# Ordering of the Pool engine's constant set-up in a hand-synchronised adaLN attention and FFN block

A Trainium2 kernel in raw Bass, reviewed for correctness before it was run.

## The reference

~~~python
import numpy as np
import jax
import jax.numpy as jnp
def _softmax(x, axis=-1):
    return jax.nn.softmax(x, axis=axis)
def _gelu(x):
    return jax.nn.gelu(x, approximate=True)
def _silu(x):
    return jax.nn.silu(x)
def _sigmoid(x):
    return jax.nn.sigmoid(x)
def _layernorm(x, axis=-1, eps=1e-05):
    m = jnp.mean(x, axis=axis, keepdims=True)
    v = jnp.var(x, axis=axis, keepdims=True)
    return (x - m) / jnp.sqrt(v + eps)
def _scatter_add(tgt, idx, src, axis=0):
    return tgt.at[idx].add(src)
def _segment_sum(src, seg, n):
    return jax.ops.segment_sum(src, seg, n)
kernel_name = 'mk_adaln_d1_jaxref_r4_d89538'
def setup_inputs(seed: int=0):
    np.random.seed(seed)
    _w = jnp.asarray
    def _L0_attn_setup():
        import jax, jax.numpy as jnp
        import numpy as np
        D_MODEL = 256
        N_HEADS = 16
        HEAD_DIM = D_MODEL // N_HEADS
        D_FF = 1024
        WINDOW = 128
        LN_EPS = 1e-05
        NEG_INF = jnp.finfo(jnp.float32).min
        def layer_norm(x, w, b):
            mu = jnp.mean(x, axis=-1, keepdims=True)
            var = jnp.mean(jnp.square(x - mu), axis=-1, keepdims=True)
            return (x - mu) * jax.lax.rsqrt(var + LN_EPS) * w + b
        key = jax.random.key(seed)
        ks = jax.random.split(key, 12)
        B, L, D = (2, 512, D_MODEL)
        s = 1.0 / np.sqrt(D)
        inp = {'x': jax.random.normal(ks[0], (B, L, D), jnp.float32), 'Wq': jax.random.normal(ks[1], (D, D), jnp.float32) * s, 'bq': jnp.zeros((D,), jnp.float32), 'Wk': jax.random.normal(ks[2], (D, D), jnp.float32) * s, 'bk': jnp.zeros((D,), jnp.float32), 'Wv': jax.random.normal(ks[3], (D, D), jnp.float32) * s, 'bv': jnp.zeros((D,), jnp.float32), 'Wo': jax.random.normal(ks[4], (D, D), jnp.float32) * s, 'bo': jnp.zeros((D,), jnp.float32), 'W1': jax.random.normal(ks[5], (D, D_FF), jnp.float32) * s, 'b1': jnp.zeros((D_FF,), jnp.float32), 'W2': jax.random.normal(ks[6], (D_FF, D), jnp.float32) * (1.0 / np.sqrt(D_FF)), 'b2': jnp.zeros((D,), jnp.float32), 'ln1_w': jnp.ones((D,), jnp.float32), 'ln1_b': jnp.zeros((D,), jnp.float32), 'ln2_w': jnp.ones((D,), jnp.float32), 'ln2_b': jnp.zeros((D,), jnp.float32)}
        return inp
    _L0_attn_in = _L0_attn_setup()
    def _L0_ffn_setup():
        import jax, jax.numpy as jnp
        import numpy as np
        DIM = 256
        def _reference_tuple_inner(x, W_r, W_k, W_v, mu_r, mu_k):
            B, T, C = x.shape
            x_prev = jnp.concatenate([jnp.zeros((B, 1, C), x.dtype), x[:, :-1, :]], axis=1)
            xr = mu_r * x + (1.0 - mu_r) * x_prev
            xk = mu_k * x + (1.0 - mu_k) * x_prev
            r = jax.nn.sigmoid(jnp.einsum('btc,dc->btd', xr, W_r))
            k = jnp.einsum('btc,dc->btd', xk, W_k)
            k_act = jnp.square(jax.nn.relu(k))
            out = r * jnp.einsum('btc,dc->btd', k_act, W_v)
            new_state = x[:, -1, :]
            return (out, new_state)
        key = jax.random.key(seed)
        ks = jax.random.split(key, 6)
        B, T, C = (8, 512, DIM)
        x = jax.random.normal(ks[0], (B, T, C), dtype=jnp.float32)
        s = 1.0 / np.sqrt(C)
        W_r = jax.random.uniform(ks[1], (C, C), jnp.float32, -s, s)
        W_k = jax.random.uniform(ks[2], (C, C), jnp.float32, -s, s)
        W_v = jax.random.uniform(ks[3], (C, C), jnp.float32, -s, s)
        mu_r = jax.random.uniform(ks[4], (C,), jnp.float32)
        mu_k = jax.random.uniform(ks[5], (C,), jnp.float32)
        return {'x': x, 'W_r': W_r, 'W_k': W_k, 'W_v': W_v, 'mu_r': mu_r, 'mu_k': mu_k}
    _L0_ffn_in = _L0_ffn_setup()
    _L0_c = _w((lambda *s: np.random.randn(*s).astype(np.float32) * 0.05)(8, 256))
    _L0_wmod = _w((lambda *s: np.random.randn(*s).astype(np.float32) * 0.05)(256, 6 * 256) * 256 ** (-0.5))
    _d = {'L0_attn_x': _L0_attn_in['x'], 'L0_attn_Wq': _L0_attn_in['Wq'], 'L0_attn_bq': _L0_attn_in['bq'], 'L0_attn_Wk': _L0_attn_in['Wk'], 'L0_attn_bk': _L0_attn_in['bk'], 'L0_attn_Wv': _L0_attn_in['Wv'], 'L0_attn_bv': _L0_attn_in['bv'], 'L0_attn_Wo': _L0_attn_in['Wo'], 'L0_attn_bo': _L0_attn_in['bo'], 'L0_attn_W1': _L0_attn_in['W1'], 'L0_attn_b1': _L0_attn_in['b1'], 'L0_attn_W2': _L0_attn_in['W2'], 'L0_attn_b2': _L0_attn_in['b2'], 'L0_attn_ln1_w': _L0_attn_in['ln1_w'], 'L0_attn_ln1_b': _L0_attn_in['ln1_b'], 'L0_attn_ln2_w': _L0_attn_in['ln2_w'], 'L0_attn_ln2_b': _L0_attn_in['ln2_b'], 'L0_ffn_W_r': _L0_ffn_in['W_r'], 'L0_ffn_W_k': _L0_ffn_in['W_k'], 'L0_ffn_W_v': _L0_ffn_in['W_v'], 'L0_ffn_mu_r': _L0_ffn_in['mu_r'], 'L0_ffn_mu_k': _L0_ffn_in['mu_k'], 'L0_c': _L0_c, 'L0_wmod': _L0_wmod}
    _x0 = _d['L0_attn_x']
    _d['L0_attn_x'] = jax.random.normal(jax.random.fold_in(jax.random.key(seed), 1), (8, 512, 256), dtype=_x0.dtype)
    del _x0
    return _d
def reference(L0_attn_x, L0_attn_Wq, L0_attn_bq, L0_attn_Wk, L0_attn_bk, L0_attn_Wv, L0_attn_bv, L0_attn_Wo, L0_attn_bo, L0_attn_W1, L0_attn_b1, L0_attn_W2, L0_attn_b2, L0_attn_ln1_w, L0_attn_ln1_b, L0_attn_ln2_w, L0_attn_ln2_b, L0_ffn_W_r, L0_ffn_W_k, L0_ffn_W_v, L0_ffn_mu_r, L0_ffn_mu_k, L0_c, L0_wmod):
    def _L0_attn_ref(x, Wq, bq, Wk, bk, Wv, bv, Wo, bo, W1, b1, W2, b2, ln1_w, ln1_b, ln2_w, ln2_b):
        import jax, jax.numpy as jnp
        import numpy as np
        D_MODEL = 256
        N_HEADS = 16
        HEAD_DIM = D_MODEL // N_HEADS
        D_FF = 1024
        WINDOW = 128
        LN_EPS = 1e-05
        NEG_INF = jnp.finfo(jnp.float32).min
        def layer_norm(x, w, b):
            mu = jnp.mean(x, axis=-1, keepdims=True)
            var = jnp.mean(jnp.square(x - mu), axis=-1, keepdims=True)
            return (x - mu) * jax.lax.rsqrt(var + LN_EPS) * w + b
        B, L, D = x.shape
        i = jnp.arange(L)[:, None]
        j = jnp.arange(L)[None, :]
        band = (j > i) | (i - j > WINDOW)
        bias = jnp.where(band, NEG_INF, 0.0).astype(x.dtype)
        h = layer_norm(x, ln1_w, ln1_b)
        q = (h @ Wq + bq).reshape(B, L, N_HEADS, HEAD_DIM)
        k = (h @ Wk + bk).reshape(B, L, N_HEADS, HEAD_DIM)
        v = (h @ Wv + bv).reshape(B, L, N_HEADS, HEAD_DIM)
        scale = 1.0 / np.sqrt(HEAD_DIM)
        scores = jnp.einsum('blhd,bmhd->bhlm', q, k) * scale + bias
        attn = jax.nn.softmax(scores, axis=-1)
        ctx = jnp.einsum('bhlm,bmhd->blhd', attn, v).reshape(B, L, D)
        x = x + ctx @ Wo + bo
        h2 = layer_norm(x, ln2_w, ln2_b)
        x = x + jax.nn.gelu(h2 @ W1 + b1) @ W2 + b2
        return x
    def _L0_ffn_ref(x, W_r, W_k, W_v, mu_r, mu_k):
        import jax, jax.numpy as jnp
        import numpy as np
        DIM = 256
        def _reference_tuple_inner(x, W_r, W_k, W_v, mu_r, mu_k):
            B, T, C = x.shape
            x_prev = jnp.concatenate([jnp.zeros((B, 1, C), x.dtype), x[:, :-1, :]], axis=1)
            xr = mu_r * x + (1.0 - mu_r) * x_prev
            xk = mu_k * x + (1.0 - mu_k) * x_prev
            r = jax.nn.sigmoid(jnp.einsum('btc,dc->btd', xr, W_r))
            k = jnp.einsum('btc,dc->btd', xk, W_k)
            k_act = jnp.square(jax.nn.relu(k))
            out = r * jnp.einsum('btc,dc->btd', k_act, W_v)
            new_state = x[:, -1, :]
            return (out, new_state)
        return _reference_tuple_inner(x, W_r, W_k, W_v, mu_r, mu_k)[0]
    x = L0_attn_x
    mod = (_silu(L0_c) @ L0_wmod).reshape(L0_c.shape[0], 6, 1, -1)
    sa, ca, ga, sb, cb, gb = (mod[:, 0], mod[:, 1], mod[:, 2], mod[:, 3], mod[:, 4], mod[:, 5])
    ga = (2 * (ga >= 0) - 1) * jnp.maximum(jnp.abs(ga), 0.25)
    gb = (2 * (gb >= 0) - 1) * jnp.maximum(jnp.abs(gb), 0.25)
    h = _layernorm(x, axis=-1) * (1 + ca) + sa
    x = x + ga * _L0_attn_ref(h, L0_attn_Wq, L0_attn_bq, L0_attn_Wk, L0_attn_bk, L0_attn_Wv, L0_attn_bv, L0_attn_Wo, L0_attn_bo, L0_attn_W1, L0_attn_b1, L0_attn_W2, L0_attn_b2, L0_attn_ln1_w, L0_attn_ln1_b, L0_attn_ln2_w, L0_attn_ln2_b)
    h = _layernorm(x, axis=-1) * (1 + cb) + sb
    x = x + gb * _L0_ffn_ref(h, L0_ffn_W_r, L0_ffn_W_k, L0_ffn_W_v, L0_ffn_mu_r, L0_ffn_mu_k)
    return x
_drawn_inputs = setup_inputs
def setup_inputs(seed=0):
    import zlib
    import numpy as np
    out = dict(_drawn_inputs(seed))
    spreads = {'L0_attn_bq': (0.0, 0.8),
     'L0_attn_bk': (0.0, 2.0),
     'L0_attn_bv': (0.0, 0.374),
     'L0_attn_bo': (0.0, 0.284),
     'L0_attn_b1': (0.0, 0.51),
     'L0_attn_b2': (0.0, 0.307),
     'L0_attn_ln1_w': (1.0, 0.6),
     'L0_attn_ln1_b': (0.0, 0.282),
     'L0_attn_ln2_w': (1.0, 0.2),
     'L0_attn_ln2_b': (0.0, 0.493)}
    factors = {'L0_ffn_W_r': 8.0,
     'L0_ffn_W_k': 3.135,
     'L0_ffn_W_v': 2.859,
     'L0_ffn_mu_r': 8.0,
     'L0_ffn_mu_k': 5.168}
    for name, (base, spread) in spreads.items():
        noise = np.random.default_rng([zlib.crc32(name.encode()), seed]).standard_normal(out[name].shape)
        drawn = base * np.exp(spread * noise) if base else spread * noise
        out[name] = jnp.asarray(drawn.astype(out[name].dtype))
    for name, factor in factors.items():
        out[name] = (out[name] * factor).astype(out[name].dtype)
    return out
~~~

## The kernel before

This version failed with a data race:

~~~text
RaceCondition: Serialization hazard (Pool instruction with Q7 core 2 reading SBUF partitions 32-47 then Pool instruction with Q7 core 0 reading SBUF partitions 32-47): the earlier instruction is Pool instruction #10 and engine Pool is only synchronized with Pool instructions through #8 when the current instruction issues; two Q7 cores both reading, or both writing, the same 16 SBUF partitions at the same time can corrupt data and hang the Pool engine (seen on trn2 hardware). Make the Pool engine wait for the earlier instruction's completion before it issues the current one.
Earlier instruction:
I-10932 :  PL TensorScalarAffineSelect out=[dt.float32@ident_set:[[128, 128], [1, 128]]] in=[R[Pool_val_1065353216_10933], dt.float32@ident_set:[[128, 128], [1, 128]]] base=0 pattern=[[-1, 128]] channel_multiplier=1 compare_op=AluOpType.not_equal fill_value=nan  update:S[pool0]++1
Current instruction:
I-10936 :  PL TensorScalarAffineSelect out=[dt.bfloat16@later_set+1984:[[62, 32], [1, 62]]] in=[R[Pool_zero], dt.bfloat16@later_set+1984:[[62, 32], [1, 62]]] base=0 pattern=[[1, 31], [0, 2]] channel_multiplier=-1 compare_op=AluOpType.is_ge fill_value=nan  update:S[pool0]++1
~~~

Parts that the change does not touch are left out, as marked.

~~~python
from contextlib import ExitStack
import concourse.bass as bass
from concourse import mybir
F32 = mybir.dt.float32
F32R = mybir.dt.float32r
BF16 = mybir.dt.bfloat16
F16 = mybir.dt.float16
I16 = mybir.dt.int16
ALU = mybir.AluOpType
ACT = mybir.ActivationFunctionType
AX = mybir.AxisListType
P = 128
EPS = 1e-5
DMA = 16
def hold(eng, sem, value):
    if value > 0:
        eng.wait_ge(sem, value)
class Banks:
    def __init__(self, banks):
        self.banks, self.free, self.at = banks, [], {}
    def take(self, key, sem, value):
        n, k = len(self.free), len(self.banks)
# ... lines 23 to 25 left out
def adaln_block(nc, x, w_attn, w_ff1, w_ff2, w_mix, w_mod, c_t, cols, bo, b2, out):
    B, L, D = x.shape
    NT = L // P
    KC = D // P
    FF = w_ff1.shape[1]
    MF = FF // P
    HD = 16
    HQ = 4
    VW = 2 * HD + 1
    SCALE = float(HD) ** -0.5
    KW = 64
    QB = 32
    WIN = P + QB
    QW = 3 * KW
    PW = 7 * QW
    GW = 4 * KW
    SR, MR = 96, 100
    NU, NG = 2 * B, 8 * B
    ctx = ExitStack()
    with ctx:
        def sb(name, shape, dt=F32):
            return ctx.enter_context(nc.sbuf_tensor(name, shape, dt))
        def sem(name):
            return ctx.enter_context(nc.semaphore(name))
        scratch = nc.dram_tensor("mod_rows", (B, 4, D), F32, kind="Internal").ap()
        bias_rows = nc.dram_tensor("bias_rows", (1, 2 * D), F32, kind="Internal").ap()
# ... lines 52 to 110 left out
        quad = ctx.enter_context(nc.psum_tensor("quad", [P, HQ, 512], F32))
        psum = [quad[:, i, :] for i in range(HQ)] + [ctx.enter_context(nc.psum_tensor(f"bank{i}", [P, 512], F32)) for i in range(HQ, 8)]
# ... lines 113 to 141 left out
        s_rout, s_rin, s_hb, s_b2 = sem("row_out"), sem("row_in"), sem("hb"), sem("b2_s")
        s_pool, s_sct, s_half, s_silu, s_modm, s_mtop = (sem(n) for n in ("pool0", "sct_s", "half_s", "silu", "modm", "mtop"))
        s_bm, s_bq, s_cv, s_ro, s_row, s_pick, s_bk = (sem(n) for n in ("bm", "bq_s", "cv_s", "ro", "row_s", "pick_s", "bk"))
        s_wah, s_wal, s_gm, s_cm, s_b1m, s_gate, s_modt, s_b1 = (sem(n) for n in (
# ... lines 146 to 148 left out
        POOL_CONST, POOL_ONES = 10, 14
        LOW_V = (0, 3)
# ... lines 151 to 174 left out
        def _(e):
# ... lines 176 to 214 left out
            def maxima(u, qt):
# ... lines 216 to 219 left out
                e.wait_ge(s_kh, 2 * (u + 1))
                for qb in range(4):
                    q0 = qt * P + qb * QB
                    pad = max(P - q0, 0)
                    for j in range(HQ):
                        rows, dst = slice(2 * HD * j, 2 * HD * (j + 1)), quad[qb * QB:(qb + 1) * QB, j, :]
                        if pad:
                            e.matmul(dst[:, 0:2 * pad].rearrange("p (c a) -> p c a", a=2), qt_hi[rows, q0:q0 + QB],
# ... lines 228 to 231 left out
            def transposes_a(n):
                if not batch(n):
                    return
                if n == 0:
                    e.wait_ge(s_pool, POOL_CONST)
                for k in range(KC):
                    bank, free = ring_s.take(("tr1", n, k), s_atl, 2 * n + k + 1)
# ... lines 239 to 412 left out
            def setup_peak():
                e.wait_ge(s_sq, 2 * KC)
                e.wait_ge(s_pool, 1)
                for k in range(KC):
                    e.matmul(pn[:, :], ones, squares[:, k, :], start=(k == 0), stop=(k == KC - 1))
# ... lines 418 to 576 left out
        def _(e):
# ... lines 578 to 738 left out
            def load_ones():
                e.wait_ge(s_pool, POOL_ONES)
                for half in range(2):
                    for a, src in enumerate((one_even, one_odd)):
# ... lines 743 to 854 left out
        def _(e):
# ... lines 856 to 913 left out
            def maxima(u, qt):
                if not 0 <= u < NU:
                    return
                if u == 0 and qt == 0:
                    e.wait_ge(s_pool, POOL_CONST - 1)
                hold(e, s_mtt, u)
                e.wait_ge(s_mxm, 4 * u + qt + 1)
# ... lines 921 to 1104 left out
            def setup_pick():
                e.wait_ge(s_pool, POOL_CONST - 1)
                e.tensor_reduce(pick[:, :], ident[:, :].rearrange("p (j a d) -> p a j d", a=2, d=HD), AX.XY, ALU.add).then_inc(s_pick, 1)
            def setup_ones():
# ... lines 1109 to 1152 left out
                shift_x(b + 1)
                output(u - 5)
                low_p(gp)
                stats_h(b + 1)
                residual_a(u - 2)
                stats_b(u - 2)
                low_p(gp + 1)
                maxima(u + 1, 1)
                low_p(gp + 2)
                normalise(gp)
                mix(u - 4)
                maxima(u + 1, 2)
                low_a(b + 1)
                normalise(gp + 1)
                maxima(u + 1, 3)
                low_b(u - 2)
                add_y(u - 3)
                if u == 0:
                    setup_gates()
                    for k in range(KC):
                        e.wait_ge(s_w1h, k + 1)
                        e.scalar_tensor_tensor(out=w1_lo[:, k, :], in0=stage_1[:, k, :], scalar=col[:, c_ln2w + k:c_ln2w + k + 1],
                                               in1=w1_hi[:, k, :].bitcast(F32), op0=ALU.mult, op1=ALU.subtract).then_inc(s_w1l, 1)
                low_m(u + 1)
                low_p(gp + 3)
                normalise(gp + 2)
                low_qk(u + 2)
                gated(u - 4)
                stats_x(b + 2)
                normalise(gp + 3)
                output(u - 4)
                maxima(u + 2, 0)
                residual_b(u - 3)
                low_p(gp + 4)
                residual_a(u - 1)
                maxima(u + 2, 1)
                normalise(gp + 4)
                rest_v(b + 1, 0)
                stats_b(u - 1)
                mix(u - 3)
                u, gp = 2 * b + 1, 8 * b + 4
                normalise(gp + 1)
                maxima(u + 1, 2)
                rest_v(b + 1, 1)
                add_y(u - 3)
                low_p(gp + 1)
                if u == 1:
                    setup_bias()
            low_b(NU - 3)
            residual_b(NU - 4)
            normalise(NG - 2)
            gated(NU - 5)
            low_p(NG - 2)
            low_p(NG - 1)
            normalise(NG - 1)
            residual_a(NU - 2)
            stats_b(NU - 2)
            output(NU - 5)
            low_b(NU - 2)
            mix(NU - 4)
            add_y(NU - 3)
            residual_b(NU - 3)
            residual_a(NU - 1)
            stats_b(NU - 1)
            gated(NU - 4)
            output(NU - 4)
            mix(NU - 3)
            low_b(NU - 1)
            add_y(NU - 2)
            residual_b(NU - 2)
            gated(NU - 3)
            output(NU - 3)
            mix(NU - 2)
            add_y(NU - 1)
            residual_b(NU - 1)
            gated(NU - 2)
            output(NU - 2)
            mix(NU - 1)
            gated(NU - 1)
            output(NU - 1)
        @block.gpsimd
        def _(e):
            def rstd_x(n):
                if not batch(n):
                    return
                e.wait_ge(s_xmv, 4 * (n + 1))
                e.tensor_scalar(ve_x[:, :], mv_x[:, :, 1], 1.0, EPS, ALU.mult, ALU.add).then_inc(s_xve, 1)
                e.wait_ge(s_xve, n + 1)
                e.tensor_tensor(rs_x[:, :], ve_x[:, :], mhalf[:, :], ALU.pow).then_inc(s_rsx, 1)
            def rstd_h(n):
                if not batch(n):
                    return
                e.wait_ge(s_hmv, 4 * (n + 1))
                hold(e, s_xa, 4 * n)
                e.tensor_scalar(nb_h[:, :], mv_h[:, :, 0], -1.0, None, ALU.mult)
                e.tensor_scalar(ve_h[:, :], mv_h[:, :, 1], 1.0, EPS, ALU.mult, ALU.add).then_inc(s_hve, 1)
                e.wait_ge(s_hve, n + 1)
                e.tensor_tensor(rs_h[:, :], ve_h[:, :], mhalf[:, :], ALU.pow).then_inc(s_hrs, 1)
                e.wait_ge(s_hrs, n + 1)
                e.tensor_tensor(nb_h[:, :], nb_h[:, :], rs_h[:, :], ALU.mult).then_inc(s_nbh, 1)
            def rstd_b(i):
                if not half_batch(i):
                    return
                e.wait_ge(s_bmv, 2 * (i + 1))
                hold(e, s_n2, 2 * i)
                e.tensor_scalar(nb_b[:, :], mv_b[:, :, 0], -1.0, None, ALU.mult)
                e.tensor_scalar(ve_b[:, :], mv_b[:, :, 1], 1.0, EPS, ALU.mult, ALU.add).then_inc(s_bve, 1)
                e.wait_ge(s_bve, i + 1)
                e.tensor_tensor(rs_b[:, :], ve_b[:, :], mhalf[:, 0:2], ALU.pow).then_inc(s_brs, 1)
                e.wait_ge(s_brs, i + 1)
                e.tensor_tensor(nb_b[:, :], nb_b[:, :], rs_b[:, :], ALU.mult).then_inc(s_nbb, 1)
            def rstd_c(i):
                if not half_batch(i):
                    return
                e.wait_ge(s_cmv, 2 * (i + 1))
                hold(e, s_n3, 2 * i)
                e.tensor_scalar(nb_c[:, :], mv_c[:, :, 0], -1.0, None, ALU.mult)
                e.tensor_scalar(ve_c[:, :], mv_c[:, :, 1], 1.0, EPS, ALU.mult, ALU.add).then_inc(s_cve, 1)
                e.wait_ge(s_cve, i + 1)
                e.tensor_tensor(rs_c[:, :], ve_c[:, :], mhalf[:, 0:2], ALU.pow).then_inc(s_crs, 1)
                e.wait_ge(s_crs, i + 1)
                e.tensor_tensor(nb_c[:, :], nb_c[:, :], rs_c[:, :], ALU.mult).then_inc(s_nbc, 1)
            def select(gp):
                if not 0 <= gp < NG:
                    return
                p = p32[gp % 2]
                tiles = p[:, :].rearrange("p (n c) -> p n c", c=QW)
                e.wait_ge(s_ex, 4 * (gp + 1))
                e.affine_select(out=tiles[:, :, 0:KW], in_=tiles[:, :, 0:KW], compare_op=ALU.is_ge, fill=0.0, base=1,
                                pattern=[[0, 7], [2, KW]], channel_multiplier=-1)
                c6 = 6 * QW + KW
                e.affine_select(out=p[:, c6:c6 + KW], in_=p[:, c6:c6 + KW], compare_op=ALU.is_ge, fill=0.0, base=1,
                                pattern=[[2, KW]], channel_multiplier=-1)
                e.affine_select(out=tiles[:, 0:6, 2 * KW:QW], in_=tiles[:, 0:6, 2 * KW:QW], compare_op=ALU.is_ge, fill=0.0, base=0,
                                pattern=[[0, 6], [-2, KW]], channel_multiplier=1).then_inc(s_sel, 1)
            def low_p(gp):
                if not 0 <= gp < NG or gp % 4 in LOW_V:
                    return
                e.wait_ge(s_ph, gp + 1)
                cut = lambda t: t[gp % 2][:, :].rearrange("p (n c) -> p n c", c=GW)[:, :, 0:QW]
                e.tensor_tensor(cut(p_lo), p32[gp % 2][:, :].rearrange("p (n c) -> p n c", c=QW), cut(p_hi),
                                ALU.subtract).then_inc(s_plp, 1)
            def bias_h(i):
                if not half_batch(i):
                    return
                n, t2 = divmod(i, 2)
                rows = h[n % 3][:, 2 * t2:2 * t2 + 2, :]
                e.wait_ge(s_xa, 4 * (n + 1))
                e.wait_ge(s_rin, DMA)
                e.tensor_tensor(rows, rows, row_b[:, 0:1, :].broadcast_to([P, 2, D]), ALU.add).then_inc(s_hb, 1)
            def bias_x(i):
                if not half_batch(i):
                    return
                rows = x1[:, 2 * (i % 2):2 * (i % 2) + 2, :]
                e.wait_ge(s_n2, 2 * (i + 1))
                e.tensor_tensor(rows, rows, row_b[:, 1:2, :].broadcast_to([P, 2, D]), ALU.add).then_inc(s_b2, 1)
            def scale_y(i):
                if not half_batch(i):
                    return
                ts = slice(2 * (i % 2), 2 * (i % 2) + 2)
                e.wait_ge(s_y, i + 1)
                e.wait_ge(s_modg, DMA * (i // 2 + 1))
                e.tensor_tensor(x1[:, ts, :], x1[:, ts, :], mod_g[:, :].rearrange("p (o c) -> p o c", o=1).broadcast_to([P, 2, D]),
                                ALU.mult).then_inc(s_yg, 1)
            def first_column(i):
                if not half_batch(i):
                    return
                hold(e, s_xk, 2 * i)
                if i % 2 == 0:
                    e.memset(h3[:, :, 0:1], 0.0).then_inc(s_zc, 1)
                else:
                    e.wait_ge(s_h3, 2 * i)
                    e.tensor_copy(h3[:, :, 0:1], h3[:, :, 2 * P:2 * P + 1]).then_inc(s_zc, 1)
            def difference(i):
                if not half_batch(i):
                    return
                e.wait_ge(s_h3, 2 * (i + 1))
                hold(e, s_vb, i)
                e.tensor_tensor(dif, h3[:, :, 1:2 * P + 1], h3[:, :, 0:2 * P], ALU.subtract).then_inc(s_dif, 1)
            def scale_o(i):
                if not half_batch(i):
                    return
                rows = tr[:, :].rearrange("p (t c) -> p t c", t=2)
                e.wait_ge(s_o1, i + 1)
                e.wait_ge(s_modo, DMA * (i // 2 + 1))
                e.tensor_tensor(rows, rows, mod_o[:, :].rearrange("p (o c) -> p o c", o=1).broadcast_to([P, 2, D]),
                                ALU.mult).then_inc(s_o2, 1)
            def setup_inv():
                e.wait_ge(s_peak, 6)
                e.tensor_tensor(inv_s[:, :], bound[:, :], mhalf[:, 0:2], ALU.pow).then_inc(s_inv, 1)
            def setup_const():
                e.memset(ones, 1.0).then_inc(s_pool, 1)
                e.memset(mhalf[:, :], -0.5).then_inc(s_pool, 1)
                e.memset(ident[:, :], 0.0).then_inc(s_pool, 1)
                e.memset(later[:, :], 1.0).then_inc(s_pool, 1)
                e.wait_ge(s_pool, 4)
                e.affine_select(out=ident[:, :], in_=ident[:, :], compare_op=ALU.not_equal, fill=1.0, base=0,
                                pattern=[[-1, P]], channel_multiplier=1).then_inc(s_pool, 1)
                for qb in range(4):
                    rows = slice(qb * QB, (qb + 1) * QB)
                    e.affine_select(out=later[rows, :], in_=later[rows, :], compare_op=ALU.is_ge, fill=0.0, base=0,
                                    pattern=[[1, QB - 1], [0, 2]], channel_multiplier=-1).then_inc(s_pool, 1)
            def setup_blocks():
                e.memset(v_blk[:, :, :, :, :], 0.0).then_inc(s_pool, 1)
            def setup_ones():
                e.memset(one_even, 0.0).then_inc(s_pool, 1)
                e.memset(one_odd, 0.0).then_inc(s_pool, 1)
                e.wait_ge(s_pool, POOL_CONST + 2)
                e.memset(one_even[:, 0:L:2], -1.0).then_inc(s_pool, 1)
                e.memset(one_odd[:, 1:L:2], -1.0).then_inc(s_pool, 1)
            setup_const()
            setup_blocks()
            rstd_x(0)
            setup_ones()
            rstd_h(0)
            setup_inv()
            bias_h(0)
            for b in range(B):
                u, gp = 2 * b, 8 * b
                difference(u - 5)
                bias_h(u + 1)
                rstd_b(u - 3)
                select(gp - 2)
                low_p(gp - 2)
                scale_y(u - 4)
                rstd_x(b + 1)
                select(gp - 1)
                select(gp)
                rstd_c(u - 4)
                first_column(u - 4)
                scale_o(u - 5)
                difference(u - 4)
                select(gp + 1)
                rstd_h(b + 1)
                u, gp = 2 * b + 1, 8 * b + 4
                low_p(gp - 3)
                rstd_b(u - 3)
                select(gp - 2)
                low_p(gp - 2)
                bias_x(u - 4)
                select(gp - 1)
                scale_o(u - 5)
                select(gp)
                scale_y(u - 4)
                rstd_c(u - 4)
                first_column(u - 4)
                bias_h(u + 1)
                select(gp + 1)
                bias_x(u - 3)
                low_p(gp + 1)
            difference(NU - 5)
            rstd_b(NU - 3)
            select(NG - 2)
            low_p(NG - 2)
            scale_y(NU - 4)
            select(NG - 1)
            rstd_c(NU - 4)
            first_column(NU - 4)
            bias_x(NU - 3)
            difference(NU - 4)
            scale_o(NU - 5)
            rstd_b(NU - 2)
            bias_x(NU - 2)
            scale_y(NU - 3)
            rstd_c(NU - 3)
            first_column(NU - 3)
            rstd_b(NU - 1)
            scale_o(NU - 4)
            difference(NU - 3)
            scale_y(NU - 2)
            rstd_c(NU - 2)
            first_column(NU - 2)
            bias_x(NU - 1)
            scale_o(NU - 3)
            difference(NU - 2)
            scale_y(NU - 1)
            rstd_c(NU - 1)
            first_column(NU - 1)
            scale_o(NU - 2)
            difference(NU - 1)
            scale_o(NU - 1)
        @block.sync
        def _(e):
            def load_x(n):
                if not batch(n):
                    return
                hold(e, s_tr1, 2 * n)
                e.dma_start(xa[:, :, :], x_t[n]).then_inc(s_x, DMA)
            def load_mod_a(n):
                if not batch(n):
                    return
                e.wait_ge(s_top, DMA)
                hold(e, s_h2, 4 * n)
                e.dma_start(mod_a[:, :, :], scratch[n, 0:2, :].rearrange("(o r) c -> o r c", o=1).broadcast_to([P, 2, D])).then_inc(s_moda, DMA)
            def stacks(u):
                if not 0 <= u < NU:
                    return
                half = u % 2
                if u == 1:
                    e.wait_ge(s_ones, 4 * DMA)
                e.wait_ge(s_ql, u + 1)
                e.wait_ge(s_kl, 2 * (u + 1))
                for j in range(HQ):
                    src = slice(2 * HD * j, 2 * HD * (j + 1))
                    hold(e, s_st, 16 * (u - 2) + 4 * (j + 1))
                    for r, part in enumerate((qt_hi, qt_lo, qt_hi)):
                        e.dma_start(q_st[2 * HD * r:2 * HD * (r + 1), half, j, :], part[src, :]).then_inc(s_stk[j], DMA)
                    for r, part in enumerate((kt_hi, kt_hi, kt_lo)):
                        e.dma_start(k_st[2 * HD * r:2 * HD * (r + 1), half, j, :], part[src, :]).then_inc(s_stk[j], DMA)
            def load_v(n, half):
                if not batch(n):
                    return
                e.wait_ge(s_v3, 2 * (n + 1))
                hold(e, s_av, 8 * n - 4 + 4 * half if n else 0)
                for a in range(2):
                    for i in range(2):
                        e.dma_start(v_blk[a:P:2, half, i:8:2, a, :], vn[KW * i:KW * (i + 1), :, 2 * half + a, :]).then_inc(s_vin[half], DMA)
            def load_residual(i):
                if not half_batch(i):
                    return
                n, t2 = divmod(i, 2)
                ts = slice(2 * t2, 2 * t2 + 2)
                hold(e, s_out, DMA * (i - 1))
                e.dma_start(x2[:, ts, :], x_t[n, :, ts, :]).then_inc(s_xb[i % 2], DMA)
            def load_mod_g(n):
                if not batch(n):
                    return
                e.wait_ge(s_gates, DMA)
                hold(e, s_yg, 2 * n)
                e.dma_start(mod_g[:, :], scratch[n:n + 1, 2, :].broadcast_to([P, D])).then_inc(s_modg, DMA)
            def load_mod_o(n):
                if not batch(n):
                    return
                e.wait_ge(s_gates, DMA)
                hold(e, s_o2, 2 * n)
                e.dma_start(mod_o[:, :], scratch[n:n + 1, 3, :].broadcast_to([P, D])).then_inc(s_modo, DMA)
            def store(i):
                if not half_batch(i):
                    return
                n, t2 = divmod(i, 2)
                ts = slice(2 * t2, 2 * t2 + 2)
                e.wait_ge(s_o3, i + 1)
                e.dma_start(out_t[n, :, ts, :], x2[:, ts, :]).then_inc(s_out, DMA)
            def load_mod():
                e.dma_start(ct_in[:, :, :], c_t.rearrange("(k p) b -> p k b", p=P)).then_inc(s_ctin, DMA)
                e.dma_start(wmod_v[0], w_mod[:, 0:2 * D].rearrange("(k p) n -> p k n", p=P)).then_inc(s_mod0, DMA)
            def load_attn():
                e.dma_start(stage_a, w_attn[:, 0:3 * D].rearrange("(k p) n -> p k n", p=P)).then_inc(s_wa, DMA)
                e.dma_start(wo[:, :, :], w_attn[:, 3 * D:4 * D].rearrange("(k p) n -> p k n", p=P)).then_inc(s_wo_in, DMA)
                e.dma_start(rowf[:, 0:D], bo.rearrange("(o c) -> o c", o=1)).then_inc(s_rows, DMA)
                e.dma_start(rowf[:, D:2 * D], b2.rearrange("(o c) -> o c", o=1)).then_inc(s_rows, DMA)
            def rows_mod():
                e.wait_ge(s_mtop, 2)
                e.dma_start(scratch[:, 0:2, :], mod_row[:, 0:2, :]).then_inc(s_top, DMA)
            def rows_bias():
                e.wait_ge(s_row, 1)
                e.dma_start(bias_rows, rowf).then_inc(s_rout, DMA)
                e.wait_ge(s_rout, DMA)
                e.dma_start(row_b[:, :, :].rearrange("p r c -> p (r c)"), bias_rows.broadcast_to([P, 2 * D])).then_inc(s_rin, DMA)
            def load_rest():
                for i in (1, 2):
                    e.dma_start(wmod_v[i], w_mod[:, i * 2 * D:(i + 1) * 2 * D].rearrange("(k p) n -> p k n", p=P)).then_inc(s_mod1, DMA)
                e.dma_start(stage_1, w_ff1.rearrange("(k p) n -> p k n", p=P)).then_inc(s_w1, DMA)
                e.dma_start(wb[:, :, :], w_mix.rearrange("(k p) n -> p k n", p=P)).then_inc(s_wb, DMA)
            load_mod()
            load_attn()
            load_x(1)
            load_rest()
            rows_bias()
            rows_mod()
            load_mod_a(1)
            for b in range(B):
                u, gp = 2 * b, 8 * b
                load_residual(u - 5)
                load_mod_o(b - 3)
                load_v(b - 1, 1)
                stacks(u)
                store(u - 6)
                load_mod_g(b - 2)
                load_residual(u - 4)
                load_v(b, 0)
                stacks(u + 1)
                if u == 0:
                    e.wait_ge(s_cm, 1)
                    e.dma_start(w2[:, :, :], w_ff2.rearrange("(m p) n -> p m n", p=P)).then_inc(s_w2, DMA)
                    e.wait_ge(s_gate, 10)
                    e.dma_start(scratch[:, 2:4, :], mod_row[:, 2:4, :]).then_inc(s_gates, DMA)
                u, gp = 2 * b + 1, 8 * b + 4
                store(u - 6)
                load_x(b + 2)
                load_mod_a(b + 2)
            load_v(B - 1, 1)
            load_residual(NU - 5)
            load_mod_o(B - 3)
            load_mod_g(B - 2)
            store(NU - 6)
            load_residual(NU - 4)
            load_mod_o(B - 2)
            store(NU - 5)
            load_residual(NU - 3)
            store(NU - 4)
# ... lines 1554 to 1561 left out
def kernel(**inputs):
# ... lines 1563 to 1567 left out
    D, H = x.shape[-1], 16
# ... lines 1569 to 1587 left out
    args = [nc.dram_tensor(k, v.shape, F32, kind="ExternalInput").ap() for k, v in arrays.items()]
    out = nc.dram_tensor("out", x.shape, F32, kind="ExternalOutput").ap()
# ... lines 1590 to 1593 left out
~~~

## The change

The set-up on the Pool engine builds an identity matrix and a four-block triangular mask `later` before the main loop starts. The mask is cut one 32-partition block at a time, and the race detector objected to such a block running behind the full-width select on `ident`. The change makes each block's select wait on `s_pool` until the preceding Pool instruction has completed, so that no two Q7 cores serve the same partitions at once. The counts on `s_pool` that other engines wait for stay as they were.

~~~diff
--- before.py
+++ after.py
@@ -1349,8 +1349,9 @@
                 e.affine_select(out=ident[:, :], in_=ident[:, :], compare_op=ALU.not_equal, fill=1.0, base=0,
                                 pattern=[[-1, P]], channel_multiplier=1).then_inc(s_pool, 1)
                 for qb in range(4):
                     rows = slice(qb * QB, (qb + 1) * QB)
+                    e.wait_ge(s_pool, 5 + qb)
                     e.affine_select(out=later[rows, :], in_=later[rows, :], compare_op=ALU.is_ge, fill=0.0, base=0,
                                     pattern=[[1, QB - 1], [0, 2]], channel_multiplier=-1).then_inc(s_pool, 1)
             def setup_blocks():
                 e.memset(v_blk[:, :, :, :, :], 0.0).then_inc(s_pool, 1)
~~~

## The check

The check is the build for the chip, then a run in the instruction-level simulator with its race detector on. The run must end, and the outputs must be finite and agree with the reference within bounds. The ways it can end:

A. it passes
B. a data race: two accesses to the same memory (SBUF, PSUM or DRAM) that nothing orders, a PSUM bank conflict among them
C. a semaphore race: a wait that different increments can meet, or an increment or clear that is not ordered with a wait and can change what the wait sees
D. deadlock or hang: instructions wait on each other for ever, whether the build finds the cycle, the simulator stops, or the run times out
E. NaN or inf turns up in an output or on the way
F. wrong values: finite, but they differ from the reference by more than the check allows
G. a read of memory that was never written or still holds another tile's data, or an access out of bounds
H. the build refuses the kernel: no space, an operand or instruction that the hardware rules do not allow, or a check of the builder such as low-precision accumulation
I. the chip stops the program with an error

## The review, before the run

**What the old message establishes.** The select on `later[32:64]` was reported as "Q7 core 0 reading SBUF partitions 32-47", while the full-width select on `ident` reads those partitions through core 2. A Pool operand that starts at partition 32 is therefore served from core 0 upward, by offset from its start. The hazard is not about bytes, since `ident` and `later` are different tensors. It covers any two Pool instructions that read, or that write, the same 16 partitions through different cores with no completion wait between them. The Trainium skill's GPSIMD reference agrees that consecutive Pool instructions are no barrier between cores.

**`s_pool` counts.**
- The four memsets give 1 to 4, `e.wait_ge(s_pool, 4)` follows, and the `ident` select gives 5.
- The new `e.wait_ge(s_pool, 5 + qb)` waits for 5, 6, 7 and 8. The four selects raise the count to 6, 7, 8 and 9.
- `setup_blocks` gives 10, equal to `POOL_CONST`. The two memsets in `setup_ones` give 11 and 12, and the wait for `POOL_CONST + 2` is 12. The last two give 13 and 14, equal to `POOL_ONES`.
- Every wait asks for a count that earlier Pool instructions reach, so there is no deadlock. Only Pool increments `s_pool` in the code shown, so no foreign increment can meet a wait.
- - The readers' thresholds (1, `POOL_CONST - 1` = 9, `POOL_CONST`, `POOL_ONES`) keep their meaning because no increment was added.

**Pairs now ordered.**
- `ident` select to `later[0:32]`: wait for 5.
- Blocks 0 to 1, 1 to 2 and 2 to 3: waits for 6, 7 and 8.
- The `later` memset before the selects: covered by the wait for 4.

**Least trusted place: the exit of the loop.** The last select works on `later[96:128]`. By the mapping above, core 0 reads and writes partitions 96-111 and core 1 takes 112-127. It raises `s_pool` to 9, and nothing on Pool waits for that 9.

The next Pool instruction is `e.memset(v_blk[:, :, :, :, :], 0.0)` in `setup_blocks`, called straight after `setup_const()`. `v_blk` spans all 128 partitions; `load_v` writes it through `v_blk[a:P:2, ...]`. In this full-width memset, cores 6 and 7 write 96-111 and 112-127. So cores 0 and 6 both write 96-111, and cores 1 and 7 both write 112-127, while Pool is synchronised only through the block-2 select (count 8). That is the "both writing" half of the rule in the message. The added waits stand in front of each block select and none stands behind the last one.

An escape would need the detector to leave memset out of this rule. A memset writes SBUF from the Q7 cores like any other Pool instruction, and the message names writes explicitly.

**Later Pool work.** `rstd_x(0)` waits on `s_xmv`, but it comes after the memset. The selects, subtracts and bias adds in the loop take full-partition slices, so each core meets its own partitions. The layout of `one_even` and `one_odd` is not shown. They come after the suspect pair, so they would not fail first.

**Values.** The `later` pattern and fills are unchanged: a one is kept where the index of the column pair is at least the row within the block. The memset that fills `later` is complete before any select reads it. The change adds no numerics, storage or operand shape, so a build refusal or a NaN is unlikely to come from it. The earlier run stopped in set-up, so the main loop remains unproven by that run.

Chances: A 0.12, B 0.80, C 0.01, D 0.02, E 0.01, F 0.02, G 0.01, H 0.01, I 0.00.

Forecast: B.

## The result

The version failed with a data race.

~~~text
RaceCondition: Serialization hazard (Pool instruction with Q7 core 0 writing SBUF partitions 96-111 then Pool instruction with Q7 core 6 writing SBUF partitions 96-111): the earlier instruction is Pool instruction #14 and engine Pool is only synchronized with Pool instructions through #13 when the current instruction issues; two Q7 cores both reading, or both writing, the same 16 SBUF partitions at the same time can corrupt data and hang the Pool engine (seen on trn2 hardware). Make the Pool engine wait for the earlier instruction's completion before it issues the current one.
Earlier instruction:
I-10942 :  PL TensorScalarAffineSelect wait:S[pool0]>=8 out=[dt.bfloat16@later_set+5952:[[62, 32], [1, 62]]] in=[R[Pool_zero], dt.bfloat16@later_set+5952:[[62, 32], [1, 62]]] base=0 pattern=[[1, 31], [0, 2]] channel_multiplier=-1 compare_op=AluOpType.is_ge fill_value=nan  update:S[pool0]++1
Current instruction:
I-10943 :  PL Memset out=[dt.float16@v_blk_set:[[4224, 128], [1, 4224]]] mode=Const constant=0  update:S[pool0]++1
~~~

## The repair

A later version passed the same check. Against the failing version:

~~~diff
--- before.py
+++ after.py
@@ -1348,18 +1348,19 @@
                 e.wait_ge(s_pool, 4)
                 e.affine_select(out=ident[:, :], in_=ident[:, :], compare_op=ALU.not_equal, fill=1.0, base=0,
                                 pattern=[[-1, P]], channel_multiplier=1).then_inc(s_pool, 1)
                 for qb in range(4):
                     rows = slice(qb * QB, (qb + 1) * QB)
                     e.wait_ge(s_pool, 5 + qb)
                     e.affine_select(out=later[rows, :], in_=later[rows, :], compare_op=ALU.is_ge, fill=0.0, base=0,
                                     pattern=[[1, QB - 1], [0, 2]], channel_multiplier=-1).then_inc(s_pool, 1)
             def setup_blocks():
+                e.wait_ge(s_pool, POOL_CONST - 1)
                 e.memset(v_blk[:, :, :, :, :], 0.0).then_inc(s_pool, 1)
             def setup_ones():
                 e.memset(one_even, 0.0).then_inc(s_pool, 1)
                 e.memset(one_odd, 0.0).then_inc(s_pool, 1)
                 e.wait_ge(s_pool, POOL_CONST + 2)
                 e.memset(one_even[:, 0:L:2], -1.0).then_inc(s_pool, 1)
                 e.memset(one_odd[:, 1:L:2], -1.0).then_inc(s_pool, 1)
             setup_const()
             setup_blocks()
~~~

## Why

**The fault.** The changed loop puts `e.wait_ge(s_pool, 5 + qb)` in front of each block select, but nothing waits behind the last one. `setup_blocks()` follows `setup_const()` directly and issues `e.memset(v_blk[:, :, :, :, :], 0.0)`.

**Which instruction is which.** The earlier instruction in the message writes `later_set+5952`. A row of `later` has 62 elements, and 96 × 62 = 5952, so this is `later[96:128]`, the trip with `qb` = 3. Its `wait:S[pool0]>=8` matches 5 + 3. The first message numbers the `ident` select #10, and four block selects follow it, so the last is #14, as the second message says.

**The arithmetic.** The four memsets, the `ident` select and the blocks `qb` = 0, 1, 2 bring `s_pool` to 8. The last wait asks for 8, so Pool then knows that everything through block 2 (#13) is complete. Block 3 raises the count to 9, and no Pool wait asks for 9 before the memset issues. That is "only synchronized with Pool instructions through #13".

**Why the cores clash.** Both messages show a block select that starts above partition 0 with its first 16 partitions served by core 0: core 0 at 32-47 in the first, core 0 at 96-111 in the second. The memset covers 128 partitions (`v_blk_set:[[4224, 128], [1, 4224]]`), and the message puts 96-111 on core 6 there. So cores 0 and 6 may write the same 16 partitions together. The two tensors differ; the shared thing is the partitions, not the bytes.

**What the first set of waits did.** Each wait stands before a select, so each clears what came earlier. The wait for 5 clears the `ident` select, which was the earlier instruction of the first message. The blocks touch disjoint partitions, so by the stated rule they do not clash with one another. The wait for 8 did matter for the memset, because it had already cleared blocks 1 and 2. Block 0 sits on the same cores as a full-width instruction. Only block 3 was left uncovered.

**The repair.** The one added line is `e.wait_ge(s_pool, POOL_CONST - 1)` at the head of `setup_blocks`. `POOL_CONST` is 10, so it asks for 9, the count that block 3's `.then_inc(s_pool, 1)` produces on completion. Pool cannot issue the memset until all cores have finished that select. This is a real ordering and not a silenced report. It cannot deadlock, because the increments to 9 come earlier in the same stream. It adds no increment, so the waits for `POOL_CONST` and `POOL_ONES` on other engines keep their meaning. The version with this line alone added passed, so nothing else in the kernel needed changing for this check.

**Not settled.** Whether the waits for 6 to 8 are still needed is not shown. With the new wait before the memset, a wait for 5 before the first block would seem enough by the message's rule (not run). The layout of `one_even` and `one_odd` is left out; the passing run shows only that the check found nothing wrong there.

## On a chip

The tool's message says that two Q7 cores writing the same 16 partitions at once "can corrupt data and hang the Pool engine (seen on trn2 hardware)", so harm on a chip is possible when the two overlap in time. The Trainium skill's GPSIMD Engine Reference supports the missing order: a core starts its share of the next Pool instruction without waiting for the other cores. No chip run of this kernel is shown.

## The review in hindsight

The review was right in letter, instruction pair and cores. The deciding step was to look past the loop that had been changed: "The added waits stand in front of each block select and none stands behind the last one." It first took the core mapping from the earlier message, then counted `s_pool` to 9 and noticed that no Pool wait asks for 9 before the memset. It also closed the possible escape, that memset might be exempt, with the message's own words about writing.

One small point was left unsaid. Under "Pairs now ordered" it lists blocks 0 to 1, 1 to 2 and 2 to 3, which is true, without saying that these pairs were no hazard. `rows = slice(qb * QB, (qb + 1) * QB)` gives them disjoint partitions, so by the message's rule those pairs do not clash. What the wait for 8 bought was that blocks 1 and 2 were complete before the memset, which is why only block 3 remained in the report.

## What to carry to other kernels

When a Pool instruction on a partition range that starts above 0 stands beside a full-width one, check both its entry and its exit: the earlier instruction must be complete before it issues, and it must be complete before the next full-width one issues. The rule goes by partitions and Q7 cores, so different tensors do not make the pair safe. When waits are added in front of each trip of a loop, count the semaphore after the last trip and find who waits for that value.
